# A change to a kernel

A Trainium2 kernel in raw Bass. Each change is traced through the code before it is run; then its result is given, and at the end why.

## The inputs

From the reference program:

~~~python
kernel_name = 'mk_seq_postln_d1_jaxref_r4_feef26'
_drawn_inputs = setup_inputs
def setup_inputs(seed: int=0):
    np.random.seed(seed)
    _w = jnp.asarray
    def _L0_attn_setup():
        import jax, jax.numpy as jnp
        import numpy as np
        B, N, C = (8, 1024, 256)
        key = jax.random.key(seed)
        k1, k2, k3 = jax.random.split(key, 3)
        x = jax.random.normal(k1, (B, N, C), dtype=jnp.float32)
        w_qkv = jax.random.normal(k2, (3 * C, C), dtype=jnp.float32) * C ** (-0.5)
        w_conv1 = jax.random.normal(k3, (C,), dtype=jnp.float32) * C ** (-0.5)
        return {'x': x, 'w_qkv': w_qkv, 'w_conv1': w_conv1}
    _L0_attn_in = _L0_attn_setup()
    def _L0_ffn_setup():
        import jax, jax.numpy as jnp
        import numpy as np
        D = 256
        H = 192
        E = 8
        K = 2
        NS = 2
        ROUTE_SCALE = 1.0
        def _gated_mlp(x, w1, w2):
            h = x @ w1.T
            y, g = jnp.split(h, 2, axis=-1)
            return y * jax.nn.silu(g) @ w2.T
        key = jax.random.key(seed)
        ks = jax.random.split(key, 6)
        s = 0.02
        return {'x': jax.random.normal(ks[0], (2, 256, D), jnp.float32), 'gate_w': jax.random.normal(ks[1], (E, D), jnp.float32) * s, 'W1': jax.random.normal(ks[2], (E, 2 * H, D), jnp.float32) * s, 'W2': jax.random.normal(ks[3], (E, D, H), jnp.float32) * s, 'Ws1': jax.random.normal(ks[4], (2 * NS * H, D), jnp.float32) * s, 'Ws2': jax.random.normal(ks[5], (D, NS * H), jnp.float32) * s}
    _L0_ffn_in = _L0_ffn_setup()
    _d = {'L0_attn_x': _L0_attn_in['x'], 'L0_attn_w_qkv': _L0_attn_in['w_qkv'], 'L0_attn_w_conv1': _L0_attn_in['w_conv1'], 'L0_ffn_gate_w': _L0_ffn_in['gate_w'], 'L0_ffn_W1': _L0_ffn_in['W1'], 'L0_ffn_W2': _L0_ffn_in['W2'], 'L0_ffn_Ws1': _L0_ffn_in['Ws1'], 'L0_ffn_Ws2': _L0_ffn_in['Ws2']}
    _x0 = _d['L0_attn_x']
    _d['L0_attn_x'] = jax.random.normal(jax.random.fold_in(jax.random.key(seed), 1), (2, 2048, 256), dtype=_x0.dtype)
    del _x0
    return _d
def setup_inputs(seed=0):
    import zlib
    import numpy as np
    out = dict(_drawn_inputs(seed))
    spreads = {}
    factors = {'L0_ffn_gate_w': 8.0,
     'L0_ffn_W1': 8.0,
     'L0_ffn_W2': 8.0,
     'L0_ffn_Ws1': 2.875,
     'L0_ffn_Ws2': 2.794}
    for name, (base, spread) in spreads.items():
        noise = np.random.default_rng([zlib.crc32(name.encode()), seed]).standard_normal(out[name].shape)
        drawn = base * np.exp(spread * noise) if base else spread * noise
        out[name] = jnp.asarray(drawn.astype(out[name].dtype))
    for name, factor in factors.items():
        out[name] = (out[name] * factor).astype(out[name].dtype)
    return out
~~~

## The kernel

This version passes the check below. Parts that the changes do not touch are left out, as marked.

~~~python
from contextlib import ExitStack
import numpy as np
import concourse.bass as bass
import concourse.mybir as mybir
F32 = mybir.dt.float32
F32R = mybir.dt.float32r
I32 = mybir.dt.int32
ALU = mybir.AluOpType
ACT = mybir.ActivationFunctionType
AX = mybir.AxisListType
RMAX = bass.bass_isa.ReduceOp.max
RADD = bass.bass_isa.ReduceOp.add
P = 128
B, N, C = 2, 2048, 256
TB = N // P
NT = B * TB
KC = C // P
E, K, H = 8, 2, 192
F = 2 * H
HS = 384
MC = HS // P
G = 4
GT = G * P
NG = NT // G
NP = NG // 2
EPS = 1e-5
SCALE = float(C) ** -0.5
CAP = B * N + P
BLOCKS = (K * B * N + E * (P - 1)) // P
NBK = -(-BLOCKS // 4) * 4
# ... lines 31 to 40 stand in the diff
        def sem(name):
            return ctx.enter_context(nc.semaphore(name))
        def pair(name):
            return [sem(f"{name}_even"), sem(f"{name}_odd")]
        xs = sb("xs", [P, NT, C])
        w1hi, w1lo = (sb(f"w1{n}", [P, E, KC, F], F32R) for n in ("hi", "lo"))
        w2hi, w2lo = (sb(f"w2{n}", [P, E, C], F32R) for n in ("hi", "lo"))
# ... lines 48 to 54 stand in the diff
        stage = sb("stage", [P, 2, 3072])
        bxhi, bxlo = ([sb(f"bx{n}{i}", [P, KC, P], F32R) for i in range(2)] for n in ("hi", "lo"))
        bhhi = [sb(f"bhhi{i}", [P, 2, P], F32R) for i in range(2)]
        bhlo = [sb(f"bhlo{i}", [P, P], F32R) for i in range(2)]
# ... lines 59 to 65 left out
        agent = sb("agent", [P, B, TB])
        tok = sb("tok", [P, B, TB])
        tok2 = sb("tok2", [P, B, TB])
        lv = sb("lv", [P, B, TB])
        att = sb("att", [P, C])
        small = sb("small", [P, B, 8])
        bst = sb("bst", [P, G, 6])
        mv = sb("mv", [P, NT, 2])
        rstd = sb("rstd", [P, NT])
        rn = sb("rn", [P, 3, TB])
        fmv = sb("fmv", [P, G, 2])
# ... lines 77 to 100 stand in the diff
        wq = mix[:, 0, :].rearrange("p (k c) -> p k c", k=KC)
        wv = mix[:, 1, :].rearrange("p (k c) -> p k c", k=KC)
# ... lines 103 to 117 stand in the diff
        agentf = agent[:].rearrange("p b t -> p (b t)")
        lvf = lv[:].rearrange("p b t -> p (b t)")
        bank_x, bank_y, bank_h, bank_t = banks[0:2], banks[2:4], banks[4:6], banks[6:8]
        s_x = [sem(f"x_loaded{n}") for n in range(2 * B)]
        s_wq, s_wkv, s_gate = sem("wq_loaded"), sem("wkv_loaded"), sem("gate_loaded")
        s_raw = [sem(f"raw_loaded{n}") for n in range(5)]
        s_whi, s_wlo, s_gset = sem("weights_hi"), sem("weights_lo"), sem("gate_split")
        s_mem, s_set = sem("cleared"), sem("constants")
        s_pad = sem("padding_written")
        s_dve, s_pe, s_act, s_pool = sem("att_vector"), sem("att_tensor"), sem("att_scalar"), sem("att_pool")
        s_ag, s_lv, s_add, s_stat, s_agg = sem("agent"), sem("token_logits"), sem("att_added"), sem("ln1_sums"), sem("ln1_stats")
        s_x2, s_xtp, s_xhi, s_xt = sem("x2"), sem("x2t_psum"), sem("x2t_hi"), sem("x2t")
        s_lg, s_sh, s_ex, s_m = sem("logits"), sem("logits_shifted"), sem("exps"), sem("chosen")
        s_pos, s_slot, s_sc = sem("positions"), sem("slots"), pair("scattered")
        (s_lsum, s_lmax, s_esum, s_rcp, s_score, s_top8, s_idx, s_sel, s_place, s_tmp) = (
            sem(f"route_{n}") for n in ("logits", "max", "sum", "reciprocal", "scores", "top8", "index", "masks",
                                        "places", "terms"))
        s_h = [sem(f"hidden_psum{m}") for m in range(MC)]
        s_sg = [sem(f"silu{m}") for m in range(MC)]
        s_pr = [sem(f"product{m}") for m in range(MC)]
        s_hhi = [sem(f"hidden_hi{m}") for m in range(MC)]
        s_ht = sem("hidden")
        s_z = [sem(f"shared_psum{u}") for u in range(2)]
        s_zev = [sem(f"shared_added{u}") for u in range(2)]
# ... lines 142 to 157 stand in the diff
               "col0", "lmax0", "lneg0", "psum_rcp0", "max1", "sum_rcp1", "att1", "col1", "lmax1", "lneg1", "psum_rcp1",
               "s0", *(n + "0" for n in NEWTON), "s1", *(n + "1" for n in NEWTON)]
        PE = ["g0", "logits0", "g1", "col0", "r0", "logits1", "col1", "r1", "s0", "value0", "s1", "value1"]
        SCALAR = ["tok_exp0", "tok_exp1", "exp0", "p0", "exp1", "p1", "std0", "value1", "std1"]
# ... lines 162 to 170 left out
        def sl(start, size=1):
            return slice(start, start + size) if isinstance(start, int) else bass.ds(start, size)
        def groups(eng, body):
# ... lines 174 to 178 left out
            for n in (NG - 1, NG):
                body(n, (n - 1) % 2)
        def later(n, by=1):
            return not isinstance(n, int) or n > by
        def more(n):
            return not isinstance(n, int) or n < NG
        def nth(n, of, k):
            return (n - 1) * of + k + 1
        def blocks(eng, step, each_four=None):
            def static(j):
                def at(d):
                    b = j + d
                    return (b // 2 + 1, b % 2, b // 4 + 1, b % 4) if 0 <= b < NBK else None
                return at
            for j in range(-AHEAD, 8):
                step(static(j))
            with eng.Fori(2, NBK // 4 - 1) as i:
# ... lines 196 to 198 left out
                def count(times, off):
# ... lines 200 to 208 left out
        def pad_regions(eng, experts):
            eng.wait_ge(s_mem, 2)
            eng.wait_ge(s_ends, 1)
            for e in experts:
                r = eng.value_load(zrow[0:1, e:e + 1], min_val=0, max_val=ROWS - P)
                eng.dma_start(rows_in[bass.ds(r, P), :], clear[:]).then_inc(s_pad, 16)
# ... lines 215 to 228 left out
        def _(sp):
            sp.dma_start(wq, w_qkv[0:C].rearrange("(k p) c -> p k c", p=P)).then_inc(s_wq, 16)
            sp.dma_start(wcol[:], w_conv).then_inc(s_wq, 16)
            for n in range(2 * B):
                half = slice(n % 2 * TB // 2, (n % 2 + 1) * TB // 2)
                sp.dma_start(xs[:, n * TB // 2:(n + 1) * TB // 2, :],
                             x[n // 2].rearrange("(p j) c -> p j c", j=TB)[:, half, :]).then_inc(s_x[n], 16)
            sp.dma_start(wkvt, w_kv_t.rearrange("(k p) c -> p k c", p=P)).then_inc(s_wkv, 16)
            sp.dma_start(wv, w_qkv[2 * C:3 * C].rearrange("(k p) c -> p k c", p=P)).then_inc(s_wkv, 16)
            sp.dma_start(gatef[:], gate_t.rearrange("(k p) e -> p k e", p=P)).then_inc(s_gate, 16)
            sp.dma_start(RAW[0][:, 0:S1].rearrange("p (k f) -> p k f", k=KC),
                         ws1_t.rearrange("(k p) f -> p k f", p=P)).then_inc(s_raw[0], 16)
            sp.dma_start(RAW[0][:, S1:].rearrange("p (m c) -> p m c", m=MC),
                         ws2_t.rearrange("(m p) c -> p m c", p=P)).then_inc(s_raw[0], 16)
            for n in range(2):
                if n == 1:
                    sp.wait_ge(s_whi, SPLIT[0])
                    sp.wait_ge(s_wlo, SPLIT[0])
                for e in range(4):
                    sp.dma_start(RAW[1 + n].rearrange("p (e k f) -> p e k f", e=4, k=KC)[:, e],
                                 w1_t[4 * n + e].rearrange("(k p) f -> p k f", p=P)).then_inc(s_raw[1 + n], 16)
            sp.wait_ge(s_whi, SPLIT[1])
            sp.wait_ge(s_wlo, SPLIT[1])
            sp.dma_start(RAW[3].rearrange("p (e c) -> p e c", e=E),
                         w2_t[:, 0:P].rearrange("e p c -> p e c")).then_inc(s_raw[3], 16)
            sp.wait_ge(s_whi, SPLIT[2])
            sp.wait_ge(s_wlo, SPLIT[2])
            for n in range(2):
                sp.dma_start(RAW[4][n * HR:(n + 1) * HR].rearrange("p (e c) -> p e c", e=E),
                             w2_t[:, P:H].rearrange("e p c -> p e c")).then_inc(s_raw[4], 16)
            sp.wait_ge(s_mem, 2)
            for n in range(IDLE):
                sp.dma_start(rows_in[E * CAP + n * P:E * CAP + (n + 1) * P, :], clear[:]).then_inc(s_pad, 16)
            pad_regions(sp, range(0, E // 2))
            for n in range(2):
                sp.wait_ge(s_sc[n], 16 * K * G * NP)
            sp.wait_ge(s_pad, 16 * (IDLE + E))
            sp.wait_ge(s_tbl, 1)
            sp.wait_ge(s_whi, SPLIT[4])
            sp.wait_ge(s_wlo, SPLIT[4])
# ... lines 269 to 292 stand in the diff
        def _(pool):
            pool.memset(ones[:], 1.0).then_inc(s_mem, 1)
            pool.memset(ident[:], 0.0)
# ... lines 296 to 302 stand in the diff
            pool.affine_select(out=tri[:], in_=tri[:], compare_op=ALU.is_gt, fill=0.0, base=0,
                               pattern=[[1, P]], channel_multiplier=-1)
# ... lines 305 to 310 stand in the diff
                for m, (dst, src) in enumerate(LO[n]):
                    pool.wait_ge(s_whi, SPLIT[n])
                    pool.tensor_tensor(dst, src, HI[n][m][0].bitcast(F32), ALU.subtract).then_inc(s_wlo, 1)
            for n in range(3):
                low(n)
            for b in range(B):
# ... lines 317 to 321 left out
            for q in range(NG):
                pool.wait_ge(s_slot, q + 1)
                for t in range(G):
                    for k in range(K):
# ... lines 326 to 342 stand in the diff
                act.wait_ge(s_raw[n], 16 * dmas)
                for dst, src in HI[n]:
                    act.activation(dst, src, ACT.Copy).then_inc(s_whi, 1)
            def channel_exp(b):
# ... lines 347 to 349 left out
                act.activation(att[:], banks[2][:, b * C:(b + 1) * C], ACT.Exp, bias=small[:, b, 0:1],
# ... lines 351 to 355 left out
            def std(b):
                act.wait_ge(s_agg, NP * (b + 1))
                act.activation(rn[:, 0, :], mv[:, b * TB:(b + 1) * TB, 1], ACT.Sqrt, bias=epst[:]).then_inc(s_act, 1)
            high(0, 2)
            for b in range(B):
# ... lines 361 to 371 left out
            def rows_hi(n):
                if later(n):
# ... lines 374 to 377 left out
            def group(n, par):
# ... lines 379 to 381 left out
                for m in range(MC):
                    buf = (par + m) % 2
                    act.wait_ge(s_h[m], n)
                    act.activation(sg[buf], banks[5 + 2 * buf][:], ACT.Silu).then_inc(s_sg[m], 1)
                    if m == 0 and later(n):
                        act.wait_ge(s_z[1], n - 1)
                    act.wait_ge(s_pr[m], n)
                    act.activation(hthi[:, m, :], prod[buf], ACT.Copy).then_inc(s_hhi[m], 1)
                if more(n):
                    rows_hi(n + 1)
                    if isinstance(n, int) and n == 2:
# ... lines 393 to 397 left out
            act.activation(att[:], banks[3][:, C:2 * C], ACT.Copy).then_inc(s_act, 1)
# ... lines 399 to 401 left out
            def step(at):
                if rows := at(1):
                    c, par, _, _ = rows
                    act.wait_ge(s_bxp[par], c)
                    act.activation(bxhi[par][:].rearrange("p k t -> p (k t)"), bank_x[par][:, 0:C],
                                   ACT.Copy).then_inc(s_bxhi[par], 1)
                if now := at(0):
                    c, par, _, _ = now
                    act.wait_ge(s_bh[par], c)
                    act.activation(bsg[par], bank_h[par][:, H:F], ACT.Silu).then_inc(s_bsg[par], 1)
                if hidden := at(-1):
                    c, par, _, _ = hidden
                    act.wait_ge(s_bhp[par], c)
                    act.activation(bhhi[par][:].rearrange("p k t -> p (k t)"), bank_t[par][:, 0:2 * P],
                                   ACT.Copy).then_inc(s_bhhi[par], 1)
                if result := at(-2):
# ... lines 418 to 424 stand in the diff
            with act.Fori(1, NG + 1) as n:
                act.wait_ge(s_var, n)
                act.activation(frn[:, 0, :], fmv[:, :, 1], ACT.Sqrt, bias=epst[:]).then_inc(s_std, 1)
        @block.tensor
        def _(pe):
            pe.wait_ge(s_wq, 32)
            pe.wait_ge(s_dve, 1)
            for k in range(KC):
                mm = pe.matmul(banks[0][:, 0:C], wide[:, 0, k * P:(k + 1) * P], wq[:, k, :],
                               start=(k == 0), stop=(k == KC - 1))
            mm.then_inc(s_pe, 1)
            def weighted_sum(bank, b, weight):
                for k in range(KC):
                    for t in range(TB):
                        mm = pe.matmul(bank[:, 8 * b + k:8 * b + k + 1], xs[:, b * TB + t, k * P:(k + 1) * P],
                                       weight[:, b, t:t + 1], start=(t == 0), stop=(t == TB - 1))
                return mm
            def with_matrix(row, spread, matrix):
                for k in range(KC):
                    mm = pe.matmul(row, spread[:, k * P:(k + 1) * P], matrix(k), start=(k == 0), stop=(k == KC - 1))
                return mm
            def channel_sums(b):
                pe.wait_ge(s_ag, TB * (b + 1))
                weighted_sum(banks[1], b, agent).then_inc(s_pe, 1)
            def channel_logits(b):
                pe.wait_ge(s_dve, dve(b, "g"))
                pe.wait_ge(s_wkv, 32)
                with_matrix(banks[2][:, b * C:(b + 1) * C], wide[:, 1 + b], lambda k: wkvt[:, k, 0:C]).then_inc(s_pe, 1)
            def column_and_r(b):
# ... lines 454 to 459 left out
                with_matrix(banks[4][:, b * C:(b + 1) * C], wide[:, 1 + b], lambda k: wv[:, k, :]).then_inc(s_pe, 1)
# ... lines 461 to 463 left out
            def value(b, row, spread):
                pe.wait_ge(s_dve, dve(b, "s"))
                with_matrix(row, spread, lambda k: wkvt[:, k, C:2 * C]).then_inc(s_pe, 1)
# ... lines 467 to 484 left out
            def places(n):
# ... lines 486 to 491 left out
                pe.matmul(banks[2][:, 64:64 + G * E].rearrange("p (t e) -> p t e", t=G), ones[:],
                          seen[:].unsqueeze(1).broadcast_to([P, G, E]), start=False, stop=True).then_inc(s_pos, 1)
            def group(n, par):
# ... lines 495 to 504 left out
                for m in range(MC):
                    buf = (par + m) % 2
                    if m == 2:
                        pe.wait_ge(s_pr[0], n)
                    elif later(n):
                        pe.wait_ge(s_pr[m + 1], n - 1)
                        if m == 0:
                            pe.wait_ge(s_zev[0], n - 1)
# ... lines 513 to 522 left out
                else:
                    pe.wait_ge(s_slot, NG)
                    pe.matmul(banks[2][:, 128:128 + E], ones[:], seen[:], start=True, stop=True).then_inc(s_cnt, 1)
                pe.wait_ge(s_pr[1], n)
                for u, bank in enumerate((banks[4 + 2 * (1 - par)], banks[3])):
                    if u == 1 and later(n):
                        pe.wait_ge(s_zev[1], n - 1)
# ... lines 530 to 542 left out
            pe.wait_ge(s_tbl, 1)
            pe.wait_ge(s_zev[1], NG)
# ... lines 545 to 555 left out
            def step(at):
                if rows := at(1):
                    c, par, quad, buf = rows
                    pe.wait_ge(s_ld[buf], 16 * quad)
# ... lines 560 to 562 left out
                if now := at(0):
                    c, par, _, buf = now
# ... lines 565 to 577 left out
                if result := at(-2):
                    c, par, _, buf = result
                    e = expert(c, par, (buf + 2) % 4)
                    pe.wait_ge(s_bht[par], c)
                    if not (isinstance(c, int) and c == 1):
                        pe.wait_ge(s_byev[par], c - 1)
# ... lines 584 to 588 left out
                    mm.then_inc(s_by[par], 1)
            blocks(pe, step, load_experts)
        @block.vector
        def _(vec):
            def spread(dst, col, scale):
                for k in range(KC):
                    ins = vec.tensor_scalar(dst[:, k * P:(k + 1) * P], ones[:], col[:, k:k + 1], scale, ALU.mult, ALU.mult)
                return ins
            vec.wait_ge(s_wq, 32)
            vec.wait_ge(s_mem, 1)
            spread(wide[:, 0, :], wcol, 1.0).then_inc(s_dve, 1)
            def dots(row, dst, b, done):
                for t in range(b * TB, (b + 1) * TB):
                    if t % (TB // 2) == 0:
                        vec.wait_ge(s_x[t // (TB // 2)], 16)
# ... lines 604 to 607 left out
            def tok_shift(b):
                vec.wait_ge(s_ag, TB * (b + 1))
                vec.tensor_tensor(tok2[:, b, :], agent[:, b, :], agent[:, b, :], ALU.subtract).then_inc(s_dve, 1)
            def spread_sums(b):
                vec.wait_ge(s_pe, pe_at(b, "g"))
                spread(wide[:, 1 + b, :], banks[1][:, 8 * b:8 * b + KC], SCALE).then_inc(s_dve, 1)
# ... lines 614 to 617 left out
            def channel_softmax(b):
# ... lines 619 to 621 left out
                vec.tensor_scalar(att[0:1, :], att[0:1, :], small[0:1, b, 7:8], None, ALU.mult).then_inc(s_dve, 1)
            def spread_column(b):
                vec.wait_ge(s_pe, pe_at(b, "col"))
                spread(wide[:, 1 + b, :], banks[3][:, 8 * b:8 * b + KC], 1.0).then_inc(s_dve, 1)
            def token_logits(b):
                vec.wait_ge(s_pe, pe_at(b, "r"))
                dots(banks[4][:, b * C:(b + 1) * C], lvf, b, s_lv)
                vec.wait_ge(s_lv, TB * (b + 1))
                vec.tensor_reduce(small[:, b, 2:3], lv[:, b, :], AX.X, ALU.max).then_inc(s_dve, 1)
                vec.wait_ge(s_pool, pool_at(b, "max"))
                vec.tensor_scalar(small[:, b, 4:5], small[:, b, 3:4], -1.0, None, ALU.mult).then_inc(s_dve, 1)
# ... lines 633 to 638 left out
            def add_attention(g, row):
                for t in range(g * G, (g + 1) * G):
                    ins = vec.scalar_tensor_tensor(xs[:, t, :], row, tokf[:, t:t + 1], xs[:, t, :], ALU.mult, ALU.add)
                ins.then_inc(s_add, 1)
                vec.wait_ge(s_add, g + 1)
                for t in range(G):
                    ins = vec.bn_stats(bst[:, t, :], xs[:, g * G + t, :])
                ins.then_inc(s_stat, 1)
                vec.wait_ge(s_stat, g + 1)
                for t in range(G):
                    ins = vec.bn_aggr(mv[:, g * G + t, :], bst[:, t, :])
                ins.then_inc(s_agg, 1)
            def inverse_std(b):
                var = mv[:, b * TB:(b + 1) * TB, 1]
# ... lines 653 to 655 left out
                vec.tensor_tensor(rn[:, 2, :], rn[:, 1, :], rn[:, 1, :], ALU.mult).then_inc(s_dve, 1)
                vec.wait_ge(s_dve, dve(b, "square"))
                vec.scalar_tensor_tensor(rn[:, 2, :], var, EPS, rn[:, 2, :], ALU.add, ALU.mult).then_inc(s_dve, 1)
                vec.wait_ge(s_dve, dve(b, "times_var"))
                vec.tensor_scalar(rn[:, 2, :], rn[:, 2, :], -0.5, 1.5, ALU.mult, ALU.add).then_inc(s_dve, 1)
                vec.wait_ge(s_dve, dve(b, "newton"))
                vec.tensor_tensor(rstd[:, b * TB:(b + 1) * TB], rn[:, 1, :], rn[:, 2, :], ALU.mult).then_inc(s_dve, 1)
                vec.wait_ge(s_dve, dve(b, "rstd"))
            vec.wait_ge(s_pe, 1)
            for b in range(B):
                dots(banks[0][:, 0:C], agentf, b, s_ag)
# ... lines 667 to 670 left out
            vec.tensor_tensor(gate[:, :, 1, :], gatef[:], gate[:, :, 0, :].bitcast(F32), ALU.subtract).then_inc(s_gset, 1)
            spread_sums(0)
            channel_max(0)
            for b in range(B):
                vec.wait_ge(s_act, act_at(b, "tok_exp"))
                vec.reciprocal(tok2[:, b, :], tok[:, b, :]).then_inc(s_dve, 1)
            for b in range(B):
                vec.wait_ge(s_dve, dve(b, "tok_rcp"))
                vec.tensor_tensor(tok[:, b, :], tok[:, b, :], tok2[:, b, :], ALU.mult).then_inc(s_dve, 1)
# ... lines 680 to 687 left out
            spread_value(0, wide[:, 1])
            vec.wait_ge(s_pe, pe_at(0, "value"))
            for g in range(NP):
                add_attention(g, banks[6][:, 0:C])
            inverse_std(0)
            vec.wait_ge(s_set, 1)
            def normalise(n, par):
                tile = (n - 1) * G if isinstance(n, int) else vec.snap((n - 1) * G)
# ... lines 696 to 702 stand in the diff
                for k in range(KC):
# ... lines 704 to 710 stand in the diff
                vec.wait_ge(s_lsum, n)
                vec.tensor_reduce(r4[:, 0], rt[:, 0], AX.X, ALU.max).then_inc(s_lmax, 1)
                vec.wait_ge(s_lmax, n)
                vec.tensor_tensor(rt[:, 1], rt[:, 0], r4[:, 0].unsqueeze(2).broadcast_to([P, G, E]),
                                  ALU.subtract).then_inc(s_sh, 1)
                vec.wait_ge(s_ex, n)
                vec.tensor_reduce(r4[:, 1], rt[:, 2], AX.X, ALU.add).then_inc(s_esum, 1)
                vec.wait_ge(s_esum, n)
                vec.reciprocal(r4[:, 2], r4[:, 1]).then_inc(s_rcp, 1)
                vec.wait_ge(s_rcp, n)
                vec.tensor_tensor(rt[:, 3], rt[:, 2], r4[:, 2].unsqueeze(2).broadcast_to([P, G, E]),
                                  ALU.mult).then_inc(s_score, 1)
                vec.wait_ge(s_score, n)
                vec.sem_inc(s_tick, 1)
                for t in range(G):
                    ins = vec.max(m8[:, t, :], rt[:, 3, t, :])
                ins.then_inc(s_top8, 1)
                vec.wait_ge(s_top8, n)
                vec.sem_inc(s_tick, 1)
                for t in range(G):
                    ins = vec.max_index(i8[:, t, :], m8[:, t, :], rt[:, 3, t, :])
                ins.then_inc(s_idx, 1)
                vec.tensor_copy(top[:, sl(tile, G), :], m8[:, :, 0:K])
                vec.wait_ge(s_idx, n)
                for k in range(K):
# ... lines 736 to 742 stand in the diff
                vec.wait_ge(s_pos, n)
                vec.tensor_tensor(rt[:, 8], banks[2][:, 64:64 + G * E].rearrange("p (t e) -> p t e", t=G),
                                  ebase[:].unsqueeze(1).broadcast_to([P, G, E]), ALU.add).then_inc(s_place, 1)
                vec.tensor_reduce(rt[:, 4, 0, :], rt[:, 7].rearrange("p t e -> p e t"), AX.X, ALU.add)
                vec.wait_ge(s_place, n)
                for k in range(K):
                    ins = vec.tensor_tensor(rt[:, 5 + k], rt[:, 5 + k], rt[:, 8], ALU.mult)
                ins.then_inc(s_tmp, 1)
                vec.wait_ge(s_tmp, n)
                vec.tensor_tensor(seen[:], seen[:], rt[:, 4, 0, :], ALU.add)
                for k in range(K):
                    with nc.allow_low_precision(reason="row numbers below 2**24: exact"):
                        ins = vec.tensor_reduce(slot[:, sl(tile, G), k:k + 1], rt[:, 5 + k], AX.X, ALU.add)
                ins.then_inc(s_slot, 1)
            steps = [0]
            def table(ins):
# ... lines 759 to 772 stand in the diff
                vec.memset(unit, 1.0)
                table(vec.tensor_copy(count, banks[2][:, 128:128 + E]))
                vec.tensor_tensor(zrow[:], count[0:1, :], ebase[0:1, :], ALU.add).then_inc(s_ends, 1)
                table(vec.tensor_tensor(over, thr[:].unsqueeze(1).broadcast_to([P, E, NT]),
# ... lines 777 to 794 stand in the diff
                    table(vec.scalar_tensor_tensor(pack[:], pack[:], float(E), near[k], ALU.mult, ALU.add))
# ... lines 796 to 802 stand in the diff
                        slots(n, tile)
                    vec.wait_ge(s_sg[m], n)
                    vec.tensor_tensor(prod[buf], banks[4 + 2 * buf][:], sg[buf], ALU.mult).then_inc(s_pr[m], 1)
                    vec.wait_ge(s_hhi[m], n)
                    vec.tensor_tensor(htlo[:, m, :], prod[buf], hthi[:, m, :].bitcast(F32), ALU.subtract).then_inc(s_ht, 1)
                    if m == 0 and more(n):
                        if isinstance(n, int) and n == 1:
# ... lines 810 to 814 left out
                    block_table()
                for u, bank in enumerate((banks[4 + 2 * (1 - par)], banks[3])):
                    if isinstance(n, int) and n <= 2:
                        vec.wait_ge(s_act, act_at(1, "value"))
# ... lines 819 to 838 stand in the diff
                    vec.wait_ge(s_bxhi[par], c)
                    vec.tensor_tensor(bxlo[par][:].rearrange("p k t -> p (k t)"), bank_x[par][:, 0:C],
                                      bxhi[par][:].rearrange("p k t -> p (k t)").bitcast(F32),
                                      ALU.subtract).then_inc(s_bx[par], 1)
                if now := at(0):
                    c, par, _, _ = now
                    vec.wait_ge(s_bsg[par], c)
                    vec.tensor_tensor(bprod[par][:, 0:H], bank_h[par][:, 0:H], bsg[par], ALU.mult)
                    vec.tensor_tensor(bprod[par][:, H:2 * P], bank_h[par][:, P:H], bsg[par][:, P:H],
                                      ALU.mult).then_inc(s_bpr[par], 1)
                if hidden := at(-1):
                    c, par, _, _ = hidden
                    vec.wait_ge(s_bhhi[par], c)
                    vec.tensor_tensor(bhlo[par][:], bank_t[par][:, 0:P], bhhi[par][:, 0, :].bitcast(F32), ALU.subtract)
                    vec.tensor_tensor(bhhi[par][HR:P, 1, :], bank_t[par][HR:P, P:2 * P],
                                      bhhi[par][HR:P, 1, :].bitcast(F32), ALU.subtract).then_inc(s_bht[par], 1)
# ... lines 855 to 869 stand in the diff
                for t in range(G):
                    ins = vec.bn_stats(bst[:, t, :], z[:, t, :])
                ins.then_inc(s_bst, 1)
                vec.wait_ge(s_bst, n)
                vec.sem_inc(s_tick, 1)
                for t in range(G):
                    ins = vec.bn_aggr(fmv[:, t, :], bst[:, t, :])
                ins.then_inc(s_var, 1)
# ... lines 878 to 880 left out
                vec.tensor_tensor(frn[:, 2, :], frn[:, 1, :], frn[:, 1, :], ALU.mult).then_inc(s_n[1], 1)
                vec.wait_ge(s_n[1], n)
                vec.scalar_tensor_tensor(frn[:, 2, :], fmv[:, :, 1], EPS, frn[:, 2, :], ALU.add, ALU.mult).then_inc(s_n[2], 1)
                vec.wait_ge(s_n[2], n)
                vec.tensor_scalar(frn[:, 2, :], frn[:, 2, :], -0.5, 1.5, ALU.mult, ALU.add).then_inc(s_n[3], 1)
                vec.wait_ge(s_n[3], n)
                vec.tensor_tensor(frn[:, 3, :], frn[:, 1, :], frn[:, 2, :], ALU.mult).then_inc(s_n[4], 1)
                vec.wait_ge(s_n[4], n)
                for t in range(G):
                    ins = vec.tensor_scalar(z[:, t, :], z[:, t, :], fmv[:, t, 0:1], frn[:, 3, t:t + 1], ALU.subtract,
                                            ALU.mult)
                ins.then_inc(s_fin, 1)
            groups(vec, final)
def kernel(**inputs):
# ... lines 895 to 899 left out
    arrays = {
        "x": laid("L0_attn_x"),
        "w_qkv": laid("L0_attn_w_qkv"),
        "w_kv_t": np.ascontiguousarray(np.transpose(inputs["L0_attn_w_qkv"])[:, C:]),
# ... lines 904 to 910 left out
    args = [nc.dram_tensor(n, a.shape, mybir.dt.from_np(a.dtype), kind="ExternalInput").ap() for n, a in arrays.items()]
    out = nc.dram_tensor("out", (B, N, C), F32, kind="ExternalOutput").ap()
# ... lines 913 to 915 left out
~~~

## The check

Each version is built for the chip and then run in the instruction-level simulator with its race detector on. The run must end, and the outputs must be finite and agree with the reference within bounds. A version can fail by a data race, a semaphore race, a deadlock, NaN or inf, wrong values, a read of memory that it has not written, or a refusal by the build. The simulator fills memory that was never written with NaN and refuses most reads of bytes that still belong to an earlier tile.

## Change 1, to the kernel above

~~~diff
--- before.py
+++ after.py
@@ -31,10 +31,13 @@
 AHEAD = 3
 IDLE = 8
 ROWS = E * CAP + IDLE * P
+CX = C + 2
+DUMMY = K * B * N
+OUTS = DUMMY + NBK * P
 HR = H - P
 def post_norm_layer(nc, x, w_qkv, w_kv_t, w_conv, gate_t, w1_t, w2_t, ws1_t, ws2_t, out):
-    rows_in = nc.dram_tensor("rows_in", [ROWS, C], F32, kind="Internal").ap()
-    rows_out = nc.dram_tensor("rows_out", [NBK * P, C], F32, kind="Internal").ap()
+    rows_in = nc.dram_tensor("rows_in", [ROWS, CX], F32, kind="Internal").ap()
+    rows_out = nc.dram_tensor("rows_out", [OUTS, C], F32, kind="Internal").ap()
     with ExitStack() as ctx:
         def sb(name, shape, dt=F32):
             return ctx.enter_context(nc.sbuf_tensor(name, shape, dt))
@@ -48,7 +51,7 @@
         w2rhi, w2rlo = (sb(f"w2r{n}", [P, E, C], F32R) for n in ("hi", "lo"))
         ws1hi, ws1lo = (sb(f"ws1{n}", [P, KC, 2 * HS], F32R) for n in ("hi", "lo"))
         ws2hi, ws2lo = (sb(f"ws2{n}", [P, MC, C], F32R) for n in ("hi", "lo"))
-        x2 = [sb(f"x2_{n}", [P, G, C]) for n in range(2)]
+        x2 = [sb(f"x2_{n}", [P, G, CX]) for n in range(2)]
         xthi, xtlo = (sb(f"xt{n}", [P, KC, GT], F32R) for n in ("hi", "lo"))
         hthi, htlo = (sb(f"ht{n}", [P, MC, GT], F32R) for n in ("hi", "lo"))
         mix = sb("mix", [P, 4, GT])
@@ -77,24 +80,26 @@
         frn = sb("frn", [P, 4, G])
         top = sb("top", [P, NT, K])
         slot = sb("slot", [P, NT, K], I32)
-        eid = sb("eid", [P, NT, K])
-        place = sb("place", [P, NT, K], I32)
+        twice = sb("twice", [P, NT])
+        row = sb("row", [P, 4])
+        spare = sb("spare", [P, NBK])
+        place = sb("place", [P, NBK], I32)
         rt = sb("rt", [P, 9, G, E])
         r4 = sb("r4", [P, 3, G])
         seen = sb("seen", [P, E])
         ebase = sb("ebase", [P, E])
-        jota = sb("jota", [1, NBK])
+        jota = sb("jota", [P, NBK])
         thr = sb("thr", [P, NT])
-        te = sb("te", [1, 2, NBK])
+        te = sb("te", [P, 2, NBK])
         tc = sb("tc", [P, 6, E])
-        clear = sb("clear", [P, C])
+        clear = sb("clear", [P, CX])
         m8 = sb("m8", [P, G, 8])
         i8 = sb("i8", [P, G, 8], mybir.dt.uint32)
         eota = sb("eota", [P, E])
         zrow = sb("zrow", [1, E], I32)
         brow = sb("brow", [1, NBK], I32)
         bexp = sb("bexp", [1, NBK], I32)
-        bexpf = sb("bexpf", [1, NBK])
+        bexpf = sb("bexpf", [P, NBK])
         pack = sb("pack", [1, NBK // 4 - 1])
         packed = sb("packed", [1, NBK // 4 - 1], I32)
         banks = [ctx.enter_context(nc.psum_tensor(f"bank{n}", [P, 512], F32)) for n in range(8)]
@@ -103,15 +108,15 @@
         wkvt = mix[:, 2:4, :]
         sg = [mix[:, n, :] for n in range(2)]
         prod = [mix[:, 2 + n, :] for n in range(2)]
-        wide = x2[0]
-        junk = x2[1]
+        wide = x2[0][:, :, 0:C]
+        junk = x2[1][:, :, 0:C]
         flat = stage[:, 0, :]
-        xg = [flat[:, n * C:(n + 1) * C] for n in range(4)]
-        bsg = [flat[:, 1024 + n * H:1024 + (n + 1) * H] for n in range(2)]
-        bprod = [flat[:, 1408 + n * 2 * P:1408 + (n + 1) * 2 * P] for n in range(2)]
-        by = [flat[:, 1920 + n * C:1920 + (n + 1) * C] for n in range(4)]
-        got = [[stage[:, k, n * G * C:(n + 1) * G * C].rearrange("p (t c) -> p t c", t=G) for n in range(2)]
-               for k in range(K)]
+        xg = [flat[:, n * CX:(n + 1) * CX] for n in range(4)]
+        bsg = [flat[:, 1040 + n * H:1040 + (n + 1) * H] for n in range(2)]
+        bprod = [flat[:, 1424 + n * 2 * P:1424 + (n + 1) * 2 * P] for n in range(2)]
+        by = [flat[:, 1936 + n * C:1936 + (n + 1) * C] for n in range(4)]
+        got = [stage[:, n, 0:G * K * C].rearrange("p (t k c) -> p t k c", t=G, k=K) for n in range(2)]
+        summed = [mix[:, 2 * n:2 * n + 2, :].rearrange("p a (t c) -> p (a t) c", c=C) for n in range(2)]
         mvf = mv[:].rearrange("p t s -> p (t s)")
         topf = top[:].rearrange("p t k -> p (t k)")
         tokf = tok[:].rearrange("p b t -> p (b t)")
@@ -142,16 +147,18 @@
         s_cnt, s_tb, s_tbl, s_pack = (sem("counts"), sem("table_steps"), sem("block_table"),
                                        sem("experts_packed"))
         s_ends = sem("ends_of_regions")
-        s_place_out = sem("result_places")
+        s_row, s_to = sem("block_rows"), sem("block_places")
         s_ld = [sem(f"rows_loaded{n}") for n in range(4)]
         s_bxp, s_bxhi, s_bx = pair("rows_t_psum"), pair("rows_t_hi"), pair("rows_t")
         s_bh, s_bsg, s_bpr = pair("expert_hidden"), pair("expert_silu"), pair("expert_product")
         s_bhp, s_bhhi, s_bht = pair("expert_ht_psum"), pair("expert_ht_hi"), pair("expert_ht")
-        s_by, s_byev, s_st = pair("expert_out"), pair("expert_row"), pair("rows_stored")
+        s_by, s_byev = pair("expert_out"), pair("expert_row")
+        s_st = [sem(f"rows_stored{n}") for n in range(4)]
         s_got, s_first, s_sum = pair("gathered"), sem("first_added"), sem("summed")
         s_bst, s_var, s_std = sem("ln2_sums"), sem("ln2_stats"), sem("ln2_std")
         s_n = [sem(f"ln2_newton{n}") for n in range(5)]
         s_fin, s_out, s_tick = sem("ln2_ready"), pair("out_stored"), sem("wait_taken")
+        s_tock = sem("load_wait_taken")
         block = ctx.enter_context(nc.Block())
         NEWTON = ("std_rcp", "square", "times_var", "newton", "rstd")
         DVE = ["tok_shift0", "tok_shift1", "g0", "max0", "tok_rcp0", "tok_rcp1", "tok0", "tok1", "sum_rcp0", "att0", "g1",
@@ -269,24 +276,29 @@
             def step(at):
                 if load := at(AHEAD):
                     c, par, quad, buf = load
+                    if not (isinstance(quad, int) and quad == 1):
+                        sp.wait_ge(s_to, (quad - 2) * 4 + buf + 1)
+                        sp.sem_inc(s_tock, 1)
                     if not (isinstance(c, int) and c <= 2):
                         sp.wait_ge(s_bxp[par], c - 2)
+                        sp.sem_inc(s_tock, 1)
                     r = sp.value_load(brow[0:1, block_id(c, par)], min_val=0, max_val=ROWS - P)
                     sp.dma_start(xg[buf], rows_in[bass.ds(r, P), :]).then_inc(s_ld[buf], 16)
-                store = at(-2)
-                if store and store[1] == 1:
-                    c, par, quad, buf = store
-                    for n in range(2):
-                        sp.wait_ge(s_byev[n], c)
-                    sp.dma_start(rows_out[sl((c - 1) * 2 * P, 2 * P), :].rearrange("(n p) c -> p n c", n=2),
-                                 flat[:, 1920 + (buf - 1) * C:1920 + (buf + 1) * C].rearrange("p (n c) -> p n c", n=2)
-                                 ).then_inc(s_st[buf // 2], 16)
             blocks(sp, step)
-            for q in range(NG):
-                sp.wait_ge(s_fin, q + 1)
-                n = q * G
-                sp.dma_start(out[n // TB].rearrange("(p j) c -> p j c", j=TB)[:, n % TB:n % TB + G, :],
-                             got[0][q % 2]).then_inc(s_out[q % 2], 16)
+            for n in range(4):
+                sp.wait_ge(s_st[n], 16 * (NBK // 4))
+            tokens = rows_out[0:DUMMY].rearrange("(b p j k) c -> b p j k c", b=B, p=P, k=K)
+            for q in range(NG + 2):
+                if q < NG:
+                    if q >= 2:
+                        sp.wait_ge(s_sum, q - 1)
+                    n = q * G
+                    sp.dma_start(got[q % 2], tokens[n // TB][:, n % TB:n % TB + G]).then_inc(s_got[q % 2], 16)
+                if q >= 2:
+                    sp.wait_ge(s_fin, q - 1)
+                    n = (q - 2) * G
+                    sp.dma_start(out[n // TB].rearrange("(p j) c -> p j c", j=TB)[:, n % TB:n % TB + G, :],
+                                 summed[q % 2]).then_inc(s_out[q % 2], 16)
             for par in range(2):
                 sp.wait_ge(s_out[par], 16 * NP)
         @block.gpsimd
@@ -296,7 +308,8 @@
             pool.memset(epst[:], EPS)
             pool.memset(seen[:], 0.0)
             pool.memset(tri[:], 1.0)
-            pool.memset(clear[:], 0.0).then_inc(s_mem, 1)
+            pool.memset(clear[:, 0:C], 0.0)
+            pool.memset(clear[:, C:CX], float(OUTS)).then_inc(s_mem, 1)
             pool.wait_ge(s_mem, 2)
             pool.affine_select(out=ident[:], in_=ident[:], compare_op=ALU.not_equal, fill=1.0, base=0,
                                pattern=[[-1, P]], channel_multiplier=1)
@@ -305,6 +318,9 @@
             pool.iota(ebase[:], [[CAP, E]], base=0, channel_multiplier=0, allow_small_or_imprecise_dtypes=True)
             pool.iota(eota[:], [[1, E]], base=0, channel_multiplier=0, allow_small_or_imprecise_dtypes=True)
             pool.iota(jota[:], [[1, NBK]], base=0, channel_multiplier=0, allow_small_or_imprecise_dtypes=True)
+            pool.iota(twice[:], [[K * N, B], [K, TB]], base=0, channel_multiplier=K * TB,
+                      allow_small_or_imprecise_dtypes=True)
+            pool.iota(spare[:], [[P, NBK]], base=DUMMY, channel_multiplier=1, allow_small_or_imprecise_dtypes=True)
             pool.iota(thr[:], [[P, NT]], base=0, channel_multiplier=0,
                       allow_small_or_imprecise_dtypes=True).then_inc(s_set, 1)
             def low(n):
@@ -326,17 +342,19 @@
                         pool.indirect_dma_start(
                             rows_in[0:E * CAP, :], bass.IndirectOffsetOnAxis(slot[:, q * G + t, k:k + 1], 0),
                             x2[q % 2][:, t, :], None).then_inc(s_sc[q % 2], 16)
-            for n in range(2):
-                pool.wait_ge(s_st[n], 16 * (NBK // 4))
-            pool.wait_ge(s_place_out, 1)
-            for q in range(NG):
-                if q >= 2:
-                    pool.wait_ge(s_out[q % 2], 16 * (q // 2))
-                for t in range(G):
-                    for k in range(K):
-                        pool.indirect_dma_start(
-                            got[k][q % 2][:, t, :], None, rows_out[:, :],
-                            bass.IndirectOffsetOnAxis(place[:, q * G + t, k:k + 1], 0)).then_inc(s_got[q % 2], 16)
+            pool.wait_ge(s_tbl, 1)
+            for j in range(NBK):
+                buf = j % 4
+                pool.wait_ge(s_ld[buf], 16 * (j // 4 + 1))
+                pool.tensor_scalar(row[:, buf:buf + 1], xg[buf][:, C + 1:CX], bexpf[:, j:j + 1], xg[buf][:, C:C + 1],
+                                   ALU.is_equal, ALU.add).then_inc(s_row, 1)
+                pool.wait_ge(s_row, j + 1)
+                pool.tensor_scalar(place[:, j:j + 1], row[:, buf:buf + 1], spare[:, j:j + 1], None,
+                                   ALU.min).then_inc(s_to, 1)
+                pool.wait_ge(s_to, j + 1)
+                pool.wait_ge(s_byev[j % 2], j // 2 + 1)
+                pool.indirect_dma_start(rows_out[:, :], bass.IndirectOffsetOnAxis(place[:, j:j + 1], 0), by[buf],
+                                        None).then_inc(s_st[buf], 16)
         @block.scalar
         def _(act):
             def high(n, dmas):
@@ -418,7 +436,7 @@
                     c, par, quad, buf = result
                     act.wait_ge(s_by[par], c)
                     if not (isinstance(quad, int) and quad == 1):
-                        act.wait_ge(s_st[buf // 2], 16 * (quad - 1))
+                        act.wait_ge(s_st[buf], 16 * (quad - 1))
                     act.activation(by[buf], bank_y[par][:, 0:C], ACT.Copy).then_inc(s_byev[par], 1)
             blocks(act, step)
             act.preload_act_table(ACT.Sqrt)
@@ -696,7 +714,7 @@
                 if later(n, 2):
                     vec.wait_ge(s_sc[par], (n - 1 - par) * (16 * K * G // 2))
                 for t in range(G):
-                    ins = vec.tensor_scalar(x2[par][:, t:t + 1, :], xs[:, sl(tile + t), :], mvf[:, sl(2 * (tile + t))],
+                    ins = vec.tensor_scalar(x2[par][:, t:t + 1, 0:C], xs[:, sl(tile + t), :], mvf[:, sl(2 * (tile + t))],
                                             rstd[:, sl(tile + t)], ALU.subtract, ALU.mult)
                 ins.then_inc(s_x2, 1)
             def rows_lo(n):
@@ -704,7 +722,7 @@
                     vec.wait_ge(s_xhi, nth(n, KC, k))
                     ins = vec.tensor_tensor(xtlo[:, k, :], banks[k][:], xthi[:, k, :].bitcast(F32), ALU.subtract)
                 ins.then_inc(s_xt, 1)
-            def route(n, tile):
+            def route(n, tile, par):
                 vec.wait_ge(s_lg, n)
                 vec.tensor_reduce(rt[:, 0], banks[2][:, 0:2 * G * E].rearrange("p (t h e) -> p t e h", t=G, h=2), AX.X,
                                   ALU.add).then_inc(s_lsum, 1)
@@ -736,7 +754,8 @@
                     ins = vec.tensor_tensor(rt[:, 5 + k], eota[:].unsqueeze(1).broadcast_to([P, G, E]),
                                             i8[:, :, k:k + 1].broadcast_to([P, G, E]), ALU.is_equal)
                 ins.then_inc(s_sel, 1)
-                vec.tensor_copy(eid[:, sl(tile, G), :], i8[:, :, 0:K])
+                vec.tensor_copy(x2[par][:, :, C + 1:CX], i8[:, :, 1:2])
+                vec.tensor_copy(x2[par][:, :, C:C + 1], twice[:, sl(tile, G)].unsqueeze(2))
                 vec.wait_ge(s_sel, n)
                 vec.tensor_tensor(rt[:, 7], rt[:, 5], rt[:, 6], ALU.add).then_inc(s_m, 1)
             def slots(n, tile):
@@ -759,14 +778,11 @@
                 steps[0] += 1
                 ins.then_inc(s_tb, 1)
                 vec.wait_ge(s_tb, steps[0])
-            count, nblk, last, unit, shift = (tc[:, n, :] for n in range(5))
+            count, nblk, last, unit = (tc[:, n, :] for n in range(4))
             bid, start = te[:, 0, :], te[:, 1, :]
             space = stage[:, 1, :]
-            grid = [space[0:1, n * NBK * E:(n + 1) * NBK * E].rearrange("p (j e) -> p j e", e=E) for n in range(2)]
+            grid = [space[:, n * NBK * E:(n + 1) * NBK * E].rearrange("p (j e) -> p j e", e=E) for n in range(2)]
             over = space[:, 2 * NBK * E:2 * NBK * E + E * NT].rearrange("p (e t) -> p e t", e=E)
-            own = [space[:, 1408 + n * NT * K * E:1408 + (n + 1) * NT * K * E].rearrange("p (s e) -> p s e", e=E)
-                   for n in range(2)]
-            flat_k = [a[:].rearrange("p t k -> p (t k)") for a in (eid, slot, place)]
             def block_table():
                 vec.wait_ge(s_cnt, 1)
                 vec.wait_ge(s_wlo, SPLIT[4])
@@ -777,18 +793,18 @@
                                         count.unsqueeze(2).broadcast_to([P, E, NT]), ALU.is_lt))
                 table(vec.tensor_reduce(nblk, over, AX.X, ALU.add))
                 table(vec.tensor_tensor_scan(last, unit, nblk, 0.0, ALU.mult, ALU.add))
-                table(vec.tensor_tensor(grid[0], jota[:].unsqueeze(2).broadcast_to([1, NBK, E]),
-                                        last[0:1, :].unsqueeze(1).broadcast_to([1, NBK, E]), ALU.is_ge))
-                table(vec.tensor_tensor(grid[1], grid[0], nblk[0:1, :].unsqueeze(1).broadcast_to([1, NBK, E]), ALU.mult))
+                table(vec.tensor_tensor(grid[0], jota[:].unsqueeze(2).broadcast_to([P, NBK, E]),
+                                        last.unsqueeze(1).broadcast_to([P, NBK, E]), ALU.is_ge))
+                table(vec.tensor_tensor(grid[1], grid[0], nblk.unsqueeze(1).broadcast_to([P, NBK, E]), ALU.mult))
                 vec.tensor_reduce(bid, grid[0], AX.X, ALU.add)
                 table(vec.tensor_reduce(start, grid[1], AX.X, ALU.add))
                 vec.tensor_scalar(bexpf[:], bid, float(E - 1), None, ALU.min)
-                vec.tensor_scalar(bexp[:], bid, float(E - 1), None, ALU.min)
+                vec.tensor_scalar(bexp[:], bid[0:1], float(E - 1), None, ALU.min)
                 table(vec.tensor_tensor(start, jota[:], start, ALU.subtract))
                 table(vec.tensor_scalar(bid, bid, float(CAP), None, ALU.mult))
-                table(vec.scalar_tensor_tensor(brow[:], start, float(P), bid, ALU.mult, ALU.add))
+                table(vec.scalar_tensor_tensor(brow[:], start[0:1], float(P), bid[0:1], ALU.mult, ALU.add))
                 vec.engine_nop().then_inc(s_tbl, 1)
-                near = [bexpf[:, o:o + NBK - 4].rearrange("o (q f) -> o q f", f=4)[:, :, f]
+                near = [bexpf[0:1, o:o + NBK - 4].rearrange("o (q f) -> o q f", f=4)[:, :, f]
                         for o, f in ((0, 2), (0, 3), (4, 0), (4, 1), (4, 2), (4, 3))]
                 table(vec.tensor_copy(pack[:], near[5]))
                 for k in (4, 3, 2, 1):
@@ -796,7 +812,7 @@
                 vec.scalar_tensor_tensor(packed[:], pack[:], float(E), near[0], ALU.mult, ALU.add).then_inc(s_pack, 1)
             def group(n, par):
                 tile = (n - 1) * G if isinstance(n, int) else vec.snap((n - 1) * G)
-                route(n, tile)
+                route(n, tile, par)
                 for m in range(MC):
                     buf = (par + m) % 2
                     if m == 2:
@@ -819,20 +835,13 @@
                         add_attention(NP + 2 * (n - 1) + u, att[:])
                     vec.wait_ge(s_z[u], n)
                     vec.tensor_tensor(xs[:, sl(tile + 2 * u, 2), :], bank[:].rearrange("p (t c) -> p t c", t=2),
-                                      x2[par][:, 2 * u:2 * u + 2, :], ALU.add).then_inc(s_zev[u], 1)
+                                      x2[par][:, 2 * u:2 * u + 2, 0:C], ALU.add).then_inc(s_zev[u], 1)
                 if isinstance(n, int) and n == 2:
                     inverse_std(1)
             normalise(1, 0)
             spread_value(1, junk[:, G - 1])
             rows_lo(1)
             groups(vec, group)
-            table(vec.tensor_tensor(shift, last, nblk, ALU.subtract))
-            table(vec.scalar_tensor_tensor(shift, shift, float(P), ebase[:], ALU.mult, ALU.subtract))
-            table(vec.tensor_tensor(own[0], eota[:].unsqueeze(1).broadcast_to([P, NT * K, E]),
-                                    flat_k[0].unsqueeze(2).broadcast_to([P, NT * K, E]), ALU.is_equal))
-            table(vec.tensor_tensor(own[1], own[0], shift.unsqueeze(1).broadcast_to([P, NT * K, E]), ALU.mult))
-            table(vec.tensor_reduce(flat_k[0], own[1], AX.X, ALU.add))
-            vec.tensor_tensor(flat_k[2], flat_k[1], flat_k[0], ALU.add).then_inc(s_place_out, 1)
             def step(at):
                 if rows := at(1):
                     c, par, _, _ = rows
@@ -855,15 +864,17 @@
             blocks(vec, step)
             def final(n, par):
                 tile = (n - 1) * G if isinstance(n, int) else vec.snap((n - 1) * G)
-                vec.wait_ge(s_got[par], (n + 1 - par) * (16 * K * G // 2))
-                z = got[0][par]
-                for t in range(G):
-                    ins = vec.scalar_tensor_tensor(z[:, t:t + 1, :], z[:, t:t + 1, :], topf[:, sl((tile + t) * K)],
+                if later(n, 2):
+                    vec.wait_ge(s_out[par], (n - 1 - par) * (16 // 2))
+                vec.wait_ge(s_got[par], (n + 1 - par) * (16 // 2))
+                z = summed[par]
+                for t in range(G):
+                    ins = vec.scalar_tensor_tensor(z[:, t:t + 1, :], got[par][:, t:t + 1, 0, :], topf[:, sl((tile + t) * K)],
                                                    xs[:, sl(tile + t), :], ALU.mult, ALU.add)
                 ins.then_inc(s_first, 1)
                 vec.wait_ge(s_first, n)
                 for t in range(G):
-                    ins = vec.scalar_tensor_tensor(z[:, t:t + 1, :], got[1][par][:, t:t + 1, :],
+                    ins = vec.scalar_tensor_tensor(z[:, t:t + 1, :], got[par][:, t:t + 1, 1, :],
                                                    topf[:, sl((tile + t) * K + 1)], z[:, t:t + 1, :], ALU.mult, ALU.add)
                 ins.then_inc(s_sum, 1)
                 vec.wait_ge(s_sum, n)
~~~

### Trace

1. Hunks in order.
   - Constants: CX=258, DUMMY=8192, BLOCKS=9208//128=71, NBK=72, OUTS=8192+9216=17408. `rows_in` becomes 258 wide and `rows_out` gets 17408 rows.
   - `x2` and `clear` are widened. `eid` and the old `place` go; `twice`, `row`, `spare` and a new `place` arrive. `jota`, `te`, `bexpf` now span 128 partitions.
   - Views: `wide`, `junk`, `xg`, `bsg`, `bprod`, `by`, `got`, and a new `summed` over `mix`.
   - Semaphores: `s_row`, `s_to`, four `s_st`, `s_tock`; `s_place_out` goes.
   - SP: a new load wait, block stores removed, contiguous loads into `got`, stores from `summed`.
   - Pool: two memsets of `clear`, two iotas, a per-block scatter instead of gathers.
   - Scalar: the `s_st[buf]` wait. Vector: two extra columns in `route`, a full-partition table, no place table, a new `final`.

2. Space. The large tensors come to 32768+49152+16384+16384+12288+6144+8256+8192+12288+8192+24576+4096+3072 = 201792 B. The printed small ones add about 8400 B, giving 210192 B. Lines 59 to 65 are left out; the names used elsewhere (`ident`, `ones`, `tri`, `gate`, `gatef`, `wcol`, `epst`) suggest about 1740 B, so about 211930 B against about 212800 B. Growth is 64+8+128+16+288+288-512 = 280 B. It looks tight but inside the limit; the total cannot be formed exactly.

3. Views of `stage`. `xg` ends at 4*258=1032, `bsg` is 1040..1424, `bprod` 1424..1936, `by` 1936..2960, all below 3072. `got[n]` takes 0..2048 of half n. `summed[n]` merges a (step 512) and t (step 256, count 2), a regular step of 256.

4. Row tags. Does the tag name the right token? `x` is laid out as token p*16+j, and `twice` gives p*32 + b*4096 + j*2, which is 2*(b*2048+p*16+j). The iota pattern has two dims of 2 and 16 for a 32-wide output; the element counts agree. Column C+1 holds `i8[:, :, 1:2]`, the second expert. Pool computes (second == block expert) + twice, hence +0 for the first choice and +1 for the second, matching `k=K` innermost in `tokens`.

5. Padding rows. `clear[:, C:CX]` is 17408, so is_equal gives 0 and the sum is 17408; `min` with `spare` (8192+128j+p, at most 17407) yields the spare row. Real tags are at most 8191, below every spare. Indices are unique within a DMA and in range. A block reads at most 127 rows past the count, and `pad_regions` writes 128. Idle blocks: at least 64 are real, so at most 8 idle ones, and IDLE is 8.

6. Are the tag columns in place before the scatter reads them? The copies stand on the vector queue ahead of `s_m` and `s_slot`; Pool waits `s_slot, q + 1`. The Trainium skill calls the VectorE queue strict FIFO, and the same queue reaches `s_slot` only after several waits on later vector results. Overwriting at n=3: `normalise` waits `s_sc[0]` >= 2*64=128, which is the 8 scatters of group 1, on the same engine ahead of `route`.

7. Full-partition table. `count` comes from an all-ones matmul, so each partition holds the same counts, and `last`, `nblk` were already full width. Grid and `over` need 1152+256=1408 elements of `stage[:, 1]`; `vec.wait_ge(s_wlo, SPLIT[4])` stands first. `bexpf` is taken from `bid` before the CAP multiply. `s_tbl` follows later waited table steps.

8. Pool's block loop, j=0: `s_ld[0]`>=16, `s_row`=1, `s_to`=1, `s_byev[0]`>=1, scatter `by[0]`. j=5: `s_ld[1]`>=32, `s_byev[1]`>=3. j=71: `s_ld[3]`>=288, `s_byev[1]`>=36. Each produced operand (`row`, `place`) is waited on before use. Is `spare` ordered from its iota? Vector waits `s_set` before the slots and Pool waits `s_slot`. None of the operands is in PSUM.

9. Buffer reuse. Load of block 4: quad=2, buf=0, wait `s_to`>=1, so Pool has read block 0's tag; `s_bxp[0]`>=1 covers the transposes. Block 71: quad=18, buf=3, `s_to`>=68, i.e. block 67. `by[buf]`: `s_st[buf]`>=16*(quad-1) is the scatter four blocks earlier, and only one is in flight per semaphore. `s_tock` has no waiter.

10. Can the new wait close a cycle? SP loading s+3 needs Pool to pass block s-2's `s_byev`. Act makes that at step s, after PE transposes block s+1, which SP loaded at its step s-2. Act for s-2 needs the scatter of s-6, already issued by Pool. So the chain always points to earlier work.

11. Removed SP store took `s_byev` waits with it; Pool now has them. Before loading `got`, SP waits all four `s_st` at 16*18=288. That covers the `xg`, `bsg`, `bprod` and `by` readers transitively, and the rows of `rows_out`: each (token, choice) lands once in 72 blocks. The old grid scratch in `stage[:, 1]` was consumed before `s_tbl`.

12. Final, n=1: `s_got[0]`>=16. n=3: `s_out[0]`>=16, `s_got[0]`>=32. n=8, par=1: `s_out[1]`>=48, `s_got[1]`>=64. SP at q=2 waits `s_sum`>=1, loads, then stores group 0 after `s_fin`>=1; q=8 and 9 store groups 6 and 7; the end count is 64. Does `mix` still have readers? Act's last read of `prod` raises `s_hhi`, on which vector waits before its blocks. Load q=2 is issued before any store that needs group 2, so nothing stalls.

13. Operands. `got` loads have p, j, k, c with the last three contiguous on both sides. The `wide` slices stay inside 0:C. Lines of PE's transposes of `x2` are left out, so their slices are not visible.

14. Weighing. No fault followed from the printed lines. The riskiest new access is Pool's read of the tag columns in `xg` while SP refills it, closed by `sp.wait_ge(s_to, (quad - 2) * 4 + buf + 1)`. What remains is builder acceptance of the iota shape and the tight space. The version is expected to pass.

Verdict before the run: it passes the check (chance of passing: 77 in 100).

### Result

The version passed the check.

## Why change 1 passed

A near version failed with a data race:

~~~text
RaceCondition: Single-core race (core 0)
WRITE(rows_out) without proper synchronization with prior op WRITE(rows_out) that updates rows_stored3 to 272, but this WRITE only waited on rows_stored3 >= 256. Both are SDMA packets (numbered per (queue, engine) ring, over the whole run, in the order their producers registered them): prior is packet #131 on SWDGE queue 0 (qPoolDynamic) engine 4; current is packet #132 on SWDGE queue 0 (qPoolDynamic) engine 0: different SDMA engines of one queue, and nothing but a waited semaphore orders packets across engines. Remedy: wait the earlier DMA's semaphore before issuing the later one, or keep eve [cut]
[cut]
~~~

From that version to this one (the hunks that bear on the fault; 2 others are left out):

~~~diff
--- before.py
+++ after.py
@@ -34,8 +34,9 @@
 CX = C + 2
 DUMMY = K * B * N
+OUTS = DUMMY + NBK * P
 HR = H - P
 def post_norm_layer(nc, x, w_qkv, w_kv_t, w_conv, gate_t, w1_t, w2_t, ws1_t, ws2_t, out):
     rows_in = nc.dram_tensor("rows_in", [ROWS, CX], F32, kind="Internal").ap()
-    rows_out = nc.dram_tensor("rows_out", [DUMMY + K * P, C], F32, kind="Internal").ap()
+    rows_out = nc.dram_tensor("rows_out", [OUTS, C], F32, kind="Internal").ap()
     with ExitStack() as ctx:
         def sb(name, shape, dt=F32):
@@ -81,4 +82,6 @@
         slot = sb("slot", [P, NT, K], I32)
         twice = sb("twice", [P, NT])
+        row = sb("row", [P, 4])
+        spare = sb("spare", [P, NBK])
         place = sb("place", [P, NBK], I32)
         rt = sb("rt", [P, 9, G, E])
@@ -145,5 +148,5 @@
                                        sem("experts_packed"))
         s_ends = sem("ends_of_regions")
-        s_to = sem("block_places")
+        s_row, s_to = sem("block_rows"), sem("block_places")
         s_ld = [sem(f"rows_loaded{n}") for n in range(4)]
         s_bxp, s_bxhi, s_bx = pair("rows_t_psum"), pair("rows_t_hi"), pair("rows_t")
@@ -304,6 +310,5 @@
             pool.memset(tri[:], 1.0)
             pool.memset(clear[:, 0:C], 0.0)
-            pool.iota(clear[:, C:CX], [[0, 2]], base=DUMMY, channel_multiplier=K,
-                      allow_small_or_imprecise_dtypes=True).then_inc(s_mem, 1)
+            pool.memset(clear[:, C:CX], float(OUTS)).then_inc(s_mem, 1)
             pool.wait_ge(s_mem, 2)
             pool.affine_select(out=ident[:], in_=ident[:], compare_op=ALU.not_equal, fill=1.0, base=0,
@@ -316,4 +321,5 @@
             pool.iota(twice[:], [[K * N, B], [K, TB]], base=0, channel_multiplier=K * TB,
                       allow_small_or_imprecise_dtypes=True)
+            pool.iota(spare[:], [[P, NBK]], base=DUMMY, channel_multiplier=1, allow_small_or_imprecise_dtypes=True)
             pool.iota(thr[:], [[P, NT]], base=0, channel_multiplier=0,
                       allow_small_or_imprecise_dtypes=True).then_inc(s_set, 1)
@@ -341,6 +347,9 @@
                 buf = j % 4
                 pool.wait_ge(s_ld[buf], 16 * (j // 4 + 1))
-                pool.tensor_scalar(place[:, j:j + 1], xg[buf][:, C + 1:CX], bexpf[:, j:j + 1], xg[buf][:, C:C + 1],
-                                   ALU.is_equal, ALU.add).then_inc(s_to, 1)
+                pool.tensor_scalar(row[:, buf:buf + 1], xg[buf][:, C + 1:CX], bexpf[:, j:j + 1], xg[buf][:, C:C + 1],
+                                   ALU.is_equal, ALU.add).then_inc(s_row, 1)
+                pool.wait_ge(s_row, j + 1)
+                pool.tensor_scalar(place[:, j:j + 1], row[:, buf:buf + 1], spare[:, j:j + 1], None,
+                                   ALU.min).then_inc(s_to, 1)
                 pool.wait_ge(s_to, j + 1)
                 pool.wait_ge(s_byev[j % 2], j // 2 + 1)
~~~

The risky place is the padding rows, which every partly filled or idle block carries and every per-block scatter must put somewhere. The line that keeps it right takes `spare[:, j:j + 1]` with `ALU.min`. The tag 17408 becomes 8192 + 128j + p, so block j has 128 spare rows of its own, up to 17407 in a tensor of 17408 rows. Real tags stop at 8191 and pass unchanged.

The near version tagged padding DUMMY + 2p, the same range for every block, and `rows_out` had only 256 spare rows. Any two blocks with padding shared a row. Its Pool loop never waits on an earlier scatter's semaphore. The only such wait inside the block loops is act's `s_st[buf]`, four blocks back.

The message fits. The prior write brings `rows_stored3` to 272, the 17th on that semaphore, block 67. The value 256 is what act waited for before filling `by[3]` for that block. The current write is likely block 68's scatter; the message does not name it.

The deciding rule, in the message and the Trainium skill's DMA page alike, is that only a waited semaphore orders DMAs across engines. Here nothing reads rows past DUMMY (`rows_out[0:DUMMY]`), so on a chip the lost dummy order should not change the output (not run).

The trace in hindsight. The forecast was right. Step 5 decided it by deriving the spare row 8192+128j+p, at most 17407. It argued uniqueness only within one DMA and range, and left unsaid that the 128j term also separates different blocks, which is the race the near version met. Step 14 named the `xg` refill as the riskiest access instead; its closing `s_to` wait is sound.

Step 2 rested on a guess for lines 59 to 65. The pass settles its space doubt and the doubt over the iota's acceptance.

To carry over. When block stores become indirect scatters with several in flight, check where padding rows land across blocks as well as within one DMA: two unordered scatters need disjoint rows, dummy rows included.
